# Order of the GpSimd work inside a pipeline step: second state-times-C product and the previous step's router arithmetic

A Trainium2 kernel in raw Bass, reviewed for correctness before it was run.

## The reference

~~~python
import numpy as np
import jax
import jax.numpy as jnp
def _softmax(x, axis=-1):
    return jax.nn.softmax(x, axis=axis)
def _gelu(x):
    return jax.nn.gelu(x, approximate=True)
def _silu(x):
    return jax.nn.silu(x)
def _sigmoid(x):
    return jax.nn.sigmoid(x)
def _layernorm(x, axis=-1, eps=1e-05):
    m = jnp.mean(x, axis=axis, keepdims=True)
    v = jnp.var(x, axis=axis, keepdims=True)
    return (x - m) / jnp.sqrt(v + eps)
def _scatter_add(tgt, idx, src, axis=0):
    return tgt.at[idx].add(src)
def _segment_sum(src, seg, n):
    return jax.ops.segment_sum(src, seg, n)
kernel_name = 'mk_conv_attn_hybrid_d2_conv_nchw256_r4_436eb7'
def setup_inputs(seed: int=0):
    np.random.seed(seed)
    _w = jnp.asarray
    def _rec_inputs():
        import jax
        import jax.numpy as jnp
        _gk = jax.random.key(seed)
        x = -0.0003929 + 0.9999 * jax.random.normal(jax.random.fold_in(_gk, 1), (16, 64, 16, 16), jnp.float32)
        return x
    x = _rec_inputs()
    def _L0_conv_setup():
        import jax, jax.numpy as jnp
        import numpy as np
        B, D, LP, P = (16, 64, 16, 16)
        N = 64
        F = LP * P
        HID = 128
        NODE_SLICES = {'A': (0, 32), 'B': (32, 48), 'C': (48, 64)}
        EDGE_TYPES = [('A', 'B'), ('B', 'A'), ('A', 'C'), ('C', 'A'), ('B', 'C'), ('C', 'B'), ('A', 'A'), ('B', 'B'), ('C', 'C')]
        E = len(EDGE_TYPES)
        ks = jax.random.split(jax.random.key(seed), 8)
        s = lambda fan: 1.0 / np.sqrt(fan)
        return {'x': jax.random.normal(ks[0], (B, D, LP, P), jnp.float32), 'W1': jax.random.normal(ks[1], (D, N), jnp.float32) * s(D), 'b1': jnp.zeros((N,), jnp.float32), 'Wl': jax.random.normal(ks[2], (E, F, HID), jnp.float32) * s(F), 'bl': jnp.zeros((E, HID), jnp.float32), 'Wr': jax.random.normal(ks[3], (E, F, HID), jnp.float32) * s(F), 'Wf': jax.random.normal(ks[4], (HID, F), jnp.float32) * s(HID), 'bf': jnp.zeros((F,), jnp.float32), 'W2': jax.random.normal(ks[5], (N, D), jnp.float32) * s(N), 'b2': jnp.zeros((D,), jnp.float32), 'period': P}
    _L0_conv_all = _L0_conv_setup()
    _L0_conv_in = {k: v for k, v in _L0_conv_all.items() if k in ('W1', 'b1', 'Wl', 'bl', 'Wr', 'Wf', 'bf', 'W2', 'b2')}
    del _L0_conv_all
    def _L1_attn_setup():
        import jax, jax.numpy as jnp
        import numpy as np
        B, T, D = (4, 1024, 64)
        EXPAND, D_STATE = (2, 16)
        INNER = D * EXPAND
        key = jax.random.key(seed)
        ks = jax.random.split(key, 8)
        s = 0.02
        return {'x': jax.random.normal(ks[0], (B, T, D), jnp.float32), 'W_in': jax.random.normal(ks[1], (D, 2 * INNER), jnp.float32) * s, 'b_in': jnp.zeros((2 * INNER,), jnp.float32), 'W_conv': jax.random.normal(ks[2], (INNER, INNER), jnp.float32) * s, 'b_conv': jnp.zeros((INNER,), jnp.float32), 'A_log': jax.random.normal(ks[3], (INNER, D_STATE), jnp.float32) * 0.01, 'W_bc': jax.random.normal(ks[4], (INNER, 2 * D_STATE), jnp.float32) * s, 'b_bc': jnp.zeros((2 * D_STATE,), jnp.float32), 'W_dt': jax.random.normal(ks[5], (INNER, INNER), jnp.float32) * s, 'b_dt': jnp.zeros((INNER,), jnp.float32), 'W_out': jax.random.normal(ks[6], (INNER, D), jnp.float32) * s, 'b_out': jnp.zeros((D,), jnp.float32)}
    _L1_attn_all = _L1_attn_setup()
    _L1_attn_in = {k: v for k, v in _L1_attn_all.items() if k in ('W_in', 'b_in', 'W_conv', 'b_conv', 'A_log', 'W_bc', 'b_bc', 'W_dt', 'b_dt', 'W_out', 'b_out')}
    del _L1_attn_all
    def _L1_ffn_setup():
        import jax, jax.numpy as jnp
        import numpy as np
        TOP_K = 2
        LN_EPS = 1e-05
        key = jax.random.key(seed)
        ks = jax.random.split(key, 8)
        B, S, D, E, H = (16, 256, 64, 8, 256)
        x = jax.random.normal(ks[0], (B, S, D), dtype=jnp.float32)
        Wr = jax.random.normal(ks[1], (D, E), dtype=jnp.float32) * 0.1
        br = jnp.zeros((E,), dtype=jnp.float32)
        ln_g = jnp.ones((E, D), dtype=jnp.float32)
        ln_b = jnp.zeros((E, D), dtype=jnp.float32)
        W1 = jax.random.normal(ks[2], (E, D, H), dtype=jnp.float32) * (1.0 / np.sqrt(D))
        b1 = jnp.zeros((E, H), dtype=jnp.float32)
        W2 = jax.random.normal(ks[3], (E, H, D), dtype=jnp.float32) * (1.0 / np.sqrt(H))
        b2 = jnp.zeros((E, D), dtype=jnp.float32)
        return {'x': x, 'Wr': Wr, 'br': br, 'ln_g': ln_g, 'ln_b': ln_b, 'W1': W1, 'b1': b1, 'W2': W2, 'b2': b2}
    _L1_ffn_all = _L1_ffn_setup()
    _L1_ffn_in = {k: v for k, v in _L1_ffn_all.items() if k in ('Wr', 'br', 'ln_g', 'ln_b', 'W1', 'b1', 'W2', 'b2')}
    del _L1_ffn_all
    return {'x': x, 'L0_conv_W1': _L0_conv_in['W1'], 'L0_conv_b1': _L0_conv_in['b1'], 'L0_conv_Wl': _L0_conv_in['Wl'], 'L0_conv_bl': _L0_conv_in['bl'], 'L0_conv_Wr': _L0_conv_in['Wr'], 'L0_conv_Wf': _L0_conv_in['Wf'], 'L0_conv_bf': _L0_conv_in['bf'], 'L0_conv_W2': _L0_conv_in['W2'], 'L0_conv_b2': _L0_conv_in['b2'], 'L1_attn_W_in': _L1_attn_in['W_in'], 'L1_attn_b_in': _L1_attn_in['b_in'], 'L1_attn_W_conv': _L1_attn_in['W_conv'], 'L1_attn_b_conv': _L1_attn_in['b_conv'], 'L1_attn_A_log': _L1_attn_in['A_log'], 'L1_attn_W_bc': _L1_attn_in['W_bc'], 'L1_attn_b_bc': _L1_attn_in['b_bc'], 'L1_attn_W_dt': _L1_attn_in['W_dt'], 'L1_attn_b_dt': _L1_attn_in['b_dt'], 'L1_attn_W_out': _L1_attn_in['W_out'], 'L1_attn_b_out': _L1_attn_in['b_out'], 'L1_ffn_Wr': _L1_ffn_in['Wr'], 'L1_ffn_br': _L1_ffn_in['br'], 'L1_ffn_ln_g': _L1_ffn_in['ln_g'], 'L1_ffn_ln_b': _L1_ffn_in['ln_b'], 'L1_ffn_W1': _L1_ffn_in['W1'], 'L1_ffn_b1': _L1_ffn_in['b1'], 'L1_ffn_W2': _L1_ffn_in['W2'], 'L1_ffn_b2': _L1_ffn_in['b2']}
def reference(x, L0_conv_W1, L0_conv_b1, L0_conv_Wl, L0_conv_bl, L0_conv_Wr, L0_conv_Wf, L0_conv_bf, L0_conv_W2, L0_conv_b2, L1_attn_W_in, L1_attn_b_in, L1_attn_W_conv, L1_attn_b_conv, L1_attn_A_log, L1_attn_W_bc, L1_attn_b_bc, L1_attn_W_dt, L1_attn_b_dt, L1_attn_W_out, L1_attn_b_out, L1_ffn_Wr, L1_ffn_br, L1_ffn_ln_g, L1_ffn_ln_b, L1_ffn_W1, L1_ffn_b1, L1_ffn_W2, L1_ffn_b2):
    import jax
    import jax.numpy as jnp
    def _L0_conv_ref(x, W1, b1, Wl, bl, Wr, Wf, bf, W2, b2, period):
        import jax, jax.numpy as jnp
        import numpy as np
        B, D, LP, P = (16, 64, 16, 16)
        N = 64
        F = LP * P
        HID = 128
        NODE_SLICES = {'A': (0, 32), 'B': (32, 48), 'C': (48, 64)}
        EDGE_TYPES = [('A', 'B'), ('B', 'A'), ('A', 'C'), ('C', 'A'), ('B', 'C'), ('C', 'B'), ('A', 'A'), ('B', 'B'), ('C', 'C')]
        E = len(EDGE_TYPES)
        b = x.shape[0]
        h = jnp.einsum('bdlp,dn->bnlp', x, W1) + b1[None, :, None, None]
        hf = h.reshape(b, N, -1)
        xt = {t: hf[:, lo:hi] for t, (lo, hi) in NODE_SLICES.items()}
        mu = {t: v.mean(axis=1) for t, v in xt.items()}
        contribs = {t: [] for t in NODE_SLICES}
        for i, (s_t, d_t) in enumerate(EDGE_TYPES):
            c = (mu[s_t] @ Wl[i] + bl[i])[:, None, :] + jnp.einsum('bnf,fh->bnh', xt[d_t], Wr[i])
            contribs[d_t].append(c)
        outs = []
        for t in ('A', 'B', 'C'):
            o = jnp.mean(jnp.stack(contribs[t]), axis=0)
            o = jax.nn.relu(o) @ Wf + bf
            outs.append(o)
        out = jnp.concatenate(outs, axis=1)
        out = out.reshape(b, N, -1, period)
        y = jnp.einsum('bnlp,nd->bdlp', out, W2) + b2[None, :, None, None]
        return y
    def _L1_attn_ref(x, W_in, b_in, W_conv, b_conv, A_log, W_bc, b_bc, W_dt, b_dt, W_out, b_out):
        import jax, jax.numpy as jnp
        import numpy as np
        B, T, D = (4, 1024, 64)
        EXPAND, D_STATE = (2, 16)
        INNER = D * EXPAND
        x_proj = x @ W_in + b_in
        x_main, x_gate = jnp.split(x_proj, 2, axis=-1)
        x_conv = jax.nn.silu(x_main @ W_conv + b_conv)
        A = -jnp.exp(A_log)
        x_bc = x_conv @ W_bc + b_bc
        B_proj, C_proj = jnp.split(x_bc, 2, axis=-1)
        dt = jax.nn.softplus(x_conv @ W_dt + b_dt)
        def scan_step(h, inputs):
            x_t, dt_t, B_t, C_t = inputs
            A_bar = jnp.exp(dt_t[..., None] * A)
            B_bar = dt_t[..., None] * B_t[:, None, :]
            h_new = A_bar * h + B_bar * x_t[..., None]
            y_t = (h_new * C_t[:, None, :]).sum(axis=-1)
            return (h_new, y_t)
        tm = lambda a: jnp.swapaxes(a, 0, 1)
        h0 = jnp.zeros((x.shape[0], INNER, D_STATE), x_conv.dtype)
        _, y_seq = jax.lax.scan(scan_step, h0, (tm(x_conv), tm(dt), tm(B_proj), tm(C_proj)))
        y = jnp.swapaxes(y_seq, 0, 1)
        y = y * jax.nn.silu(x_gate)
        return y @ W_out + b_out
    def _L1_ffn_ref(x, Wr, br, ln_g, ln_b, W1, b1, W2, b2):
        import jax, jax.numpy as jnp
        import numpy as np
        TOP_K = 2
        LN_EPS = 1e-05
        B, S, D = x.shape
        N = B * S
        xt = x.reshape(N, D)
        logits = xt @ Wr + br
        probs = jax.nn.softmax(logits, axis=-1)
        top_p, top_idx = jax.lax.top_k(probs, TOP_K)
        weights = top_p / top_p.sum(axis=-1, keepdims=True)
        mu = xt.mean(axis=-1, keepdims=True)
        var = ((xt - mu) ** 2).mean(axis=-1, keepdims=True)
        xn = (xt - mu) * jax.lax.rsqrt(var + LN_EPS)
        xe = xn[None, :, :] * ln_g[:, None, :] + ln_b[:, None, :]
        h = jax.nn.gelu(jnp.einsum('end,edh->enh', xe, W1) + b1[:, None, :], approximate=False)
        y = jnp.einsum('enh,ehd->end', h, W2) + b2[:, None, :]
        y_tok = jnp.transpose(y, (1, 0, 2))
        sel = jnp.take_along_axis(y_tok, top_idx[:, :, None], axis=1)
        out = (weights[:, :, None] * sel).sum(axis=1)
        return out.reshape(B, S, D)
    def _gn(v, G=32, eps=1e-05):
        B_, C_, H_, W_ = v.shape
        g = v.reshape(B_, G, C_ // G, H_, W_)
        m = jnp.mean(g, axis=(2, 3, 4), keepdims=True)
        s = jnp.var(g, axis=(2, 3, 4), keepdims=True)
        return ((g - m) / jnp.sqrt(s + eps)).reshape(v.shape)
    def _ln_c(v, eps=1e-06):
        m = jnp.mean(v, axis=1, keepdims=True)
        s = jnp.var(v, axis=1, keepdims=True)
        return (v - m) / jnp.sqrt(s + eps)
    def _ln_t(v, eps=1e-05):
        m = jnp.mean(v, axis=-1, keepdims=True)
        s = jnp.var(v, axis=-1, keepdims=True)
        return (v - m) / jnp.sqrt(s + eps)
    def _to_tokens(v):
        B_, C_, H_, W_ = v.shape
        return v.reshape(B_, C_, H_ * W_).transpose(0, 2, 1)
    def _from_tokens(t, like):
        B_, C_, H_, W_ = like.shape
        return t.transpose(0, 2, 1).reshape(B_, C_, H_, W_)
    x = x + _L0_conv_ref(_gn(x), L0_conv_W1, L0_conv_b1, L0_conv_Wl, L0_conv_bl, L0_conv_Wr, L0_conv_Wf, L0_conv_bf, L0_conv_W2, L0_conv_b2, 16)
    t = _to_tokens(x)
    t = t + _L1_attn_ref(_ln_t(t), L1_attn_W_in, L1_attn_b_in, L1_attn_W_conv, L1_attn_b_conv, L1_attn_A_log, L1_attn_W_bc, L1_attn_b_bc, L1_attn_W_dt, L1_attn_b_dt, L1_attn_W_out, L1_attn_b_out)
    t = t + _L1_ffn_ref(_ln_t(t), L1_ffn_Wr, L1_ffn_br, L1_ffn_ln_g, L1_ffn_ln_b, L1_ffn_W1, L1_ffn_b1, L1_ffn_W2, L1_ffn_b2)
    x = _from_tokens(t, x)
    return x
_drawn_inputs = setup_inputs
def setup_inputs(seed=0):
    import zlib
    import numpy as np
    out = dict(_drawn_inputs(seed))
    spreads = {'L0_conv_b1': (0.0, 0.1),
     'L0_conv_bl': (0.0, 0.1),
     'L0_conv_bf': (0.0, 0.1),
     'L0_conv_b2': (0.0, 0.1),
     'L1_attn_b_in': (0.0, 0.8),
     'L1_attn_b_conv': (0.0, 0.8),
     'L1_attn_b_bc': (0.0, 0.8),
     'L1_attn_b_dt': (0.0, 0.8),
     'L1_attn_b_out': (0.0, 2.0),
     'L1_ffn_br': (0.0, 2.0),
     'L1_ffn_ln_g': (1.0, 0.6),
     'L1_ffn_ln_b': (0.0, 0.8),
     'L1_ffn_b1': (0.0, 2.0),
     'L1_ffn_b2': (0.0, 2.0)}
    factors = {'L1_attn_W_in': 8.0,
     'L1_attn_W_conv': 8.0,
     'L1_attn_A_log': 8.0,
     'L1_attn_W_bc': 8.0,
     'L1_attn_W_dt': 8.0,
     'L1_attn_W_out': 8.0,
     'L1_ffn_Wr': 8.0,
     'L1_ffn_W1': 8.0,
     'L1_ffn_W2': 8.0}
    for name, (base, spread) in spreads.items():
        noise = np.random.default_rng([zlib.crc32(name.encode()), seed]).standard_normal(out[name].shape)
        drawn = base * np.exp(spread * noise) if base else spread * noise
        out[name] = jnp.asarray(drawn.astype(out[name].dtype))
    for name, factor in factors.items():
        out[name] = (out[name] * factor).astype(out[name].dtype)
    return out
~~~

## The kernel before

This version passed the check below.

Parts that the change does not touch are left out, as marked.

~~~python
import concourse.bass as bass
from concourse import mybir
from contextlib import ExitStack
B, D, HW = 16, 64, 256
HALF = B // 2
G = HALF
T = 2 * HW
HID, NODES, NE = 128, 64, 9
NODE = {"A": (0, 32), "B": (32, 48), "C": (48, 64)}
EDGES = [("A", "B"), ("B", "A"), ("A", "C"), ("C", "A"), ("B", "C"), ("C", "B"), ("A", "A"), ("B", "B"), ("C", "C")]
INNER, ST = 128, 16
BLK = INNER // ST
NBLK = INNER // BLK
SLOTS = NBLK // 2
CHUNKS = 4
BY_PE = (8, 9, 10, 11, 12, 13, 14, 15)
EXP, FH = 8, 256
KC = FH // 128
NROWS = EXP * KC + NE + 2 + 1 + 1 + 1 + EXP + 1 + EXP + EXP
EPS = 1e-5
R, _at = {}, 0
for _name, _n in (("b1", EXP * KC), ("bl", NE), ("b_in", 2), ("b_conv", 1), ("b_dt", 1),
# ... lines 23 to 26 left out
SEMS = """ld_x0 ld_x1 ld_rows ld_wgn ld_wr ld_wl ld_wf ld_wssm ld_ffn ld_dup
# ... lines 28 to 41 left out
def build(nc, x, cW1, cb1, Wl, bl, Wr, Wf, bf, cW2, cb2, W_in, b_in, W_conv, b_conv, A_log, W_bc, b_bc,
          W_dt, b_dt, W_out, b_out, fWr, fbr, ln_g, ln_b, W1, b1, W2, b2, out):
    fp32, f32r = mybir.dt.float32, mybir.dt.float32r
    ALU = mybir.AluOpType
    ACT = mybir.ActivationFunctionType
    AX = mybir.AxisListType.X
    dt_dram = nc.dram_tensor("dt_scratch", (2, BLK, NBLK, T), fp32, kind="Internal").ap()
    u_dram = nc.dram_tensor("u_scratch", (2, BLK, NBLK, T), fp32, kind="Internal").ap()
    ctx = ExitStack()
    with ctx:
        def sb(name, shape, dt=fp32):
            return ctx.enter_context(nc.sbuf_tensor(name, shape, dt))
        S = {n: ctx.enter_context(nc.semaphore(n)) for n in SEMS}
# ... lines 55 to 118 left out
        RING = 8
# ... lines 120 to 132 left out
        HB = 6
# ... lines 134 to 173 left out
        P = ctx.enter_context(nc.psum_tensor("P", [128, 8, 512], fp32))
        BB = 2
        XD, XA, XB, XC, YS = 3, 4, 5, 6, 7
        LAST = EXP * KC * (G - 1)
# ... lines 178 to 225 left out
            for h in range(2):
                sp_.dma_start(cW1bd[64 * h:64 * h + 64, NODES * h:NODES * h + NODES], cW1).then_inc(S["ld_wgn"], 16)
            sp_.dma_start(cb1s[:, :], rep(cb1, 0, 128)).then_inc(S["ld_wgn"], 16)
            for fh in range(2):
                sp_.dma_start(Wrs_raw[:, :, fh, :], Wr[:, 128 * fh:128 * fh + 128, :].rearrange("i f n -> f i n")).then_inc(S["ld_wr"], 16)
            for fh in range(2):
                sp_.dma_start(Wls[:, :, fh, :], Wl[:, 128 * fh:128 * fh + 128, :].rearrange("i f n -> f i n")).then_inc(S["ld_wl"], 16)
            sp_.dma_start(Wfs[:, :], Wf).then_inc(S["ld_wf"], 16)
            sp_.dma_start(bfs[:, :], rep(bf, 0, 128)).then_inc(S["ld_wf"], 16)
            def row(name, ap, off=0):
                sp_.dma_start(rows[R[name] + off:R[name] + off + ap.shape[0], 0:ap.shape[-1]], ap).then_inc(S["ld_rows"], 16)
            row("b1", b1.rearrange("e (k f) -> (e k) f", f=128))
            row("bl", bl)
            sp_.dma_start(rows[R["b_in"]:R["b_in"] + 1, :], b_in[0:INNER].unsqueeze(0)).then_inc(S["ld_rows"], 16)
            sp_.dma_start(rows[R["b_in"] + 1:R["b_in"] + 2, :].rearrange("p (q c e) -> p q c e", q=4, c=4),
                          b_in[INNER:2 * INNER].rearrange("(c q e) -> q c e", c=4, q=4).unsqueeze(0)).then_inc(S["ld_rows"], 16)
            row("b_conv", b_conv.unsqueeze(0))
            row("b_dt", b_dt.unsqueeze(0))
            sp_.dma_start(bbc[:, :], b_bc.rearrange("(a s) -> a s", a=2)).then_inc(S["ld_rows"], 16)
            for h in range(2):
                for name, ap in (("b_out", b_out.unsqueeze(0)), ("b2", b2), ("cb2", cb2.unsqueeze(0)), ("ln_g", ln_g), ("ln_b", ln_b)):
                    n = ap.shape[0]
                    sp_.dma_start(rows[R[name]:R[name] + n, 64 * h:64 * h + 64], ap).then_inc(S["ld_rows"], 16)
            sp_.wait_ge(S["k_b2"], 1)
            for h in range(2):
                for r in range(2):
                    sp_.dma_start(b2f[16 * h + EXP * r:16 * h + EXP * r + EXP, 64 * h:64 * h + 64], b2).then_inc(S["ld_b2"], 16)
            sp_.wait_ge(S["k_zero"], 8)
            for h in range(2):
                sp_.dma_start(cW2bd[64 * h:64 * h + 64, 64 * h:64 * h + 64], cW2).then_inc(S["ld_wf"], 16)
            for h in range(2):
                sp_.dma_start(W1r[64 * h:64 * h + 64, :, :], W1.rearrange("e d n -> d e n")).then_inc(S["ld_ffn"], 16)
            sp_.dma_start(W2s[:, :, :, :], W2.rearrange("e (k p) d -> p e k d", p=128)).then_inc(S["ld_dup"], 16)
            for h in range(2):
                sp_.dma_start(Wrt[64 * h:64 * h + 64, h, :], fWr).then_inc(S["ld_dup"], 16)
            sp_.dma_start(brs[:, :], rep(fbr, 0, 128)).then_inc(S["ld_dup"], 16)
            for g in range(2):
                sp_spread(sp_, g, g % 2)
            for g in range(2, G):
                sp_spread(sp_, g, g % 2)
                sp_out(sp_, g - 2, g % 2)
            sp_out(sp_, G - 2, 0)
            sp_out(sp_, G - 1, 1, (0,))
            sp_.wait_ge(S["out_sem"], 32 * G)
        def step_input(eng, by, g, p):
            eng.wait_ge(S["sp_ln"], g + 1)
            eng.wait_ge(S["sp_relu"], g + 1)
            since(eng, "dt_out", 16 * (g - 1))
            since(eng, "dlo", g - 1)
            by.tensor_tensor(dts[:, p, :], rl[:, :], sp[:, :], ALU.add).then_inc(S["dt"], 1)
            eng.wait_ge(S["dt"], g + 1)
            by.tensor_tensor(u[:, :], dts[:, p, :], xc[:, p, :], ALU.mult).then_inc(S["u"], 1)
        def pool_restart(eng, g, c):
            if 4 * c not in BY_PE:
                since(eng, f"dt_in{c}", loads(c, g))
            gp.memset(av[:, 4 * c:4 * c + 4, :].rearrange("p m (h f) -> p m h f", h=2)[:, :, :, 0:1], 0.0).then_inc(S["col0"], 1)
        def pool_slot(eng, g, p, n):
            eng.wait_ge(S["scan"], SLOTS * g + n + 1)
            if n == 0:
                eng.wait_ge(S["cs"], g + 1)
            at = (SLOTS * g + n) % RING
            gp.tensor_tensor(hs[:, at, :, :], hs[:, at, :, :],
                             rep(Cs[:, p, :], 1, 2), ALU.mult).then_inc(S["cm"], 1)
        def pool_pair(eng, g, p, r):
            eng.wait_ge(S["me"], EXP * g + 2 * r + 2)
            if r == 0:
                since(eng, "out_sem", 32 * g)
                eng.wait_ge(S["bt"], g + 1)
                prev = t1[:, p:p + 2, :]
            else:
                eng.wait_ge(S["acc"], EXP * g + 2 * r)
                prev = acc[:, :, :]
            at = 2 * (r % 2)
            done = gp.tensor_tensor(acc[:, :, :], prev, mes[:, at:at + 2, :], ALU.add)
            if r < EXP // 2 - 1:
                done.then_inc(S["acc"], 2)
            else:
                done.then_inc(S["acc"], 1)
                eng.wait_ge(S["acc"], EXP * g + EXP - 1)
                gp.tensor_tensor(acc[:, 0, :], acc[:, 0, :], acc[:, 1, :], ALU.add).then_inc(S["acc"], 1)
        def pool_dlo(eng, g):
            eng.wait_ge(S["dhi"], g + 1)
            gp.tensor_tensor(D2[0:64, :], dts[64:128, g % 2, :], D2[64:128, :], ALU.subtract).then_inc(S["dlo"], 1)
        def pool_x2(eng, g):
            eng.wait_ge(S["xn2"], 2 * (g + 1))
            since(eng, "f1", EXP * KC * g)
            eng.wait_ge(S["u"], so_far(g, 3))
            eng.wait_ge(S["cm"], SLOTS * (g + 1) + 1)
            for h in range(2):
                q = slice(64 * h, 64 * h + 64)
                gp.tensor_copy(X2[q, HW * h:HW * h + HW], xn[q, :]).then_inc(S["xh2"], 1)
            for h in range(2):
                q, o = slice(64 * h, 64 * h + 64), slice(64 - 64 * h, 128 - 64 * h)
                eng.wait_ge(S["xh2"], 2 * g + h + 1)
                low = gp.tensor_tensor(X2[o, HW * h:HW * h + HW], xn[q, :], X2[q, HW * h:HW * h + HW], ALU.subtract)
            low.then_inc(S["xl2"], 1)
        def pool_router(eng, g):
            eng.wait_ge(S["xl2"], g + 1)
            eng.wait_ge(S["o2"], g + 1)
            gp.tensor_tensor(rt[:, 3], rt[:, 2], rep(rv[:, 2], 2, EXP), ALU.mult).then_inc(S["num"], 1)
            eng.wait_ge(S["num"], g + 1)
            gp.tensor_tensor(rt[:, 4], rt[:, 3], rt[:, 1], ALU.add).then_inc(S["wt"], 1)
            eng.wait_ge(S["wt"], g + 1)
            eng.wait_ge(S["rden"], g + 1)
            gp.tensor_tensor(rt[:, 5], rt[:, 4], rep(rv[:, 5], 2, EXP), ALU.mult).then_inc(S["wn"], 1)
            eng.wait_ge(S["wn"], g + 1)
            w4 = rt[:, 5].rearrange("p (q h) e -> p q h e", h=2)
            since(eng, "wtr", 2 * g)
            gp.tensor_copy(vv[:, :, :, 0, :].bitcast(f32r), w4).then_inc(S["vhi"], 1)
            eng.wait_ge(S["vhi"], g + 1)
            gp.tensor_tensor(vv[:, :, :, 1, :], w4, vv[:, :, :, 0, :], ALU.subtract).then_inc(S["vlo"], 1)
        @block.gpsimd
        def _(eng):
            gp.memset(cW1bd[:, :], 0.0).then_inc(S["k_cw1"], 1)
            gp.memset(b2f[:, :], 0.0).then_inc(S["k_b2"], 1)
            gp.memset(ident[:, :], 0.0).then_inc(S["k_zero"], 1)
            gp.memset(avg_m[:, :], 0.0).then_inc(S["k_zero"], 1)
            gp.memset(cW2bd[:, :], 0.0).then_inc(S["k_zero"], 1)
            gp.memset(Wrt[:, :, :], 0.0).then_inc(S["k_zero"], 1)
            gp.memset(pair_m[:, :], 0.5).then_inc(S["k_zero"], 1)
            gp.memset(gsel[:, :], 1.0).then_inc(S["k_zero"], 1)
            gp.memset(selWf[:, :, :, :], 0.0).then_inc(S["k_zero"], 1)
            gp.memset(selS[:, :, :], 0.0).then_inc(S["k_zero"], 1)
            gp.memset(bhl[:, :].bitcast(fp32), 0.0).then_inc(S["bhl"], 1)
            gp.memset(ones[:, :].bitcast(fp32), 1.0).then_inc(S["bhl"], 1)
            gp.memset(wT[:, :].bitcast(fp32), 0.0).then_inc(S["k_wt"], 1)
            gp.memset(Wzs[:, :, :], 0.0).then_inc(S["k_zero"], 1)
            gp.memset(Wgs[:, :, :], 0.0).then_inc(S["k_zero"], 1)
            eng.wait_ge(S["k_zero"], 10)
            for h in range(2):
                gp.memset(avg_m[64 * h:64 * h + 64, 64 * h:64 * h + 64], 1.0 / D).then_inc(S["k_misc"], 1)
            eng.wait_ge(S["k_misc"], 2)
            gp.affine_select(out=ident[:, :], in_=ident[:, :], compare_op=ALU.not_equal, fill=1.0, base=0,
                             pattern=[[-1, 128]], channel_multiplier=1).then_inc(S["k_ident"], 1)
            pv = pair_m[:, :].rearrange("p (a b) -> p a b", b=2)
            gp.affine_select(out=pv, in_=pv, compare_op=ALU.is_ge, fill=0.0, base=0,
                             pattern=[[-2, 64], [0, 2]], channel_multiplier=1).then_inc(S["k_sel"], 1)
            gp.affine_select(out=gsel[:, :], in_=gsel[:, :], compare_op=ALU.is_ge, fill=0.0, base=0,
                             pattern=[[-BLK, NBLK]], channel_multiplier=1).then_inc(S["k_sel"], 1)
            gp.affine_select(out=selWf[:, :, :, :], in_=selWf[:, :, :, :], compare_op=ALU.not_equal, fill=1.0, base=0,
                             pattern=[[-1, EXP], [-2 * EXP, 2], [0, 64]], channel_multiplier=1).then_inc(S["k_sel"], 1)
            eng.wait_ge(S["k_sel"], 3)
            gp.affine_select(out=pv, in_=pv, compare_op=ALU.is_ge, fill=0.0, base=1,
                             pattern=[[2, 64], [0, 2]], channel_multiplier=-1).then_inc(S["k_sel"], 1)
            gp.affine_select(out=gsel[:, :], in_=gsel[:, :], compare_op=ALU.is_ge, fill=0.0, base=BLK - 1,
                             pattern=[[BLK, NBLK]], channel_multiplier=-1).then_inc(S["k_sel"], 1)
            gp.affine_select(out=selWf[:, :, :, :], in_=selWf[:, :, :, :], compare_op=ALU.not_equal, fill=1.0, base=-EXP,
                             pattern=[[-1, EXP], [-2 * EXP, 2], [0, 64]], channel_multiplier=1).then_inc(S["k_sel"], 1)
            gp.memset(epst[:, :], EPS).then_inc(S["k_misc"], 1)
            gp.memset(eps2t[:, :], EPS * EPS).then_inc(S["k_misc"], 1)
            gp.memset(onet[:, :], 1.0).then_inc(S["k_misc"], 1)
            for e in range(EXP):
                gp.memset(rank[:, :, e:e + 1], float(EXP - e)).then_inc(S["k_misc"], 1)
            eng.wait_ge(S["k_ident"], 1)
            gp.tensor_tensor(cen_m[:, :], ident[:, :], avg_m[:, :], ALU.subtract).then_inc(S["k_misc"], 1)
            for k, m in enumerate(BY_PE):
                gp.tensor_tensor(selD[:, k, :].rearrange("p (s e) -> p s e", e=BLK), rep(ident[:, BLK * k:BLK * k + BLK], 1, ST),
                                 rep(ident[:, BLK * m:BLK * m + BLK], 1, ST), ALU.add).then_inc(S["k_seld"], 1)
            for m in range(4):
                gp.tensor_copy(sel0[:, m, :].rearrange("p (s e) -> p s e", e=BLK),
                               rep(ident[:, BLK * m:BLK * m + BLK], 1, ST)).then_inc(S["k_sel0"], 1)
            eng.wait_ge(S["ld_wr"], 32)
            for ti, t in enumerate("ABC"):
                e0, e1, e2 = node_edges(t)
                gp.tensor_tensor(Wrsum[:, ti], Wrs_raw[:, e0], Wrs_raw[:, e1], ALU.add).then_inc(S["wrs_ready"], 1)
            eng.wait_ge(S["wrs_ready"], 3)
            for ti, t in enumerate("ABC"):
                gp.tensor_tensor(Wrsum[:, ti], Wrsum[:, ti], Wrs_raw[:, node_edges(t)[2]], ALU.add).then_inc(S["wrs_ready"], 1)
            eng.wait_ge(S["ld_ffn"], 32)
            eng.wait_ge(S["cols_ev"], 1)
            gp.tensor_tensor(W1g[:, :, :], W1r[:, :, :], rep(cols[:, R["ln_g"]:R["ln_g"] + EXP], 2, FH),
                             ALU.mult).then_inc(S["ffn_g"], 1)
            eng.wait_ge(S["ffn_h"], 1)
            gp.tensor_tensor(W1L[:, :, :], W1g[:, :, :], W1H[:, :, :], ALU.subtract).then_inc(S["ffn_l"], 1)
            eng.wait_ge(S["ld_b2"], 64)
            gp.tensor_copy(b2h[:, 0, :], b2f[:, :]).then_inc(S["b2r"], 1)
            eng.wait_ge(S["b2r"], 1)
            gp.tensor_tensor(b2h[:, 1, :], b2f[:, :], b2h[:, 0, :], ALU.subtract).then_inc(S["b2r"], 1)
            eng.wait_ge(S["res_ready"], 4)
            pool_restart(eng, 0, 2)
            pool_restart(eng, 0, 3)
            pool_restart(eng, 0, 0)
            eng.wait_ge(S["col0"], 3)
            pool_dlo(eng, 0)
            def body(i, p, nxt, nxt2, prev):
                q = 1 - p
                def weighted(lo):
                    if prev is not None:
                        pool_pair(eng, prev, q, lo // 2)
                if i == 0:
                    eng.wait_ge(S["dlo"], 1)
                pool_slot(eng, i, p, 0)
                if i == 0:
                    pool_restart(eng, 0, 1)
                if i == 0:
                    pool_slot(eng, i, p, 1)
                if nxt is not None:
                    step_input(eng, gp, nxt, q)
                if prev is not None:
                    pool_x2(eng, prev)
                    pool_router(eng, prev)
                if i > 0:
                    pool_slot(eng, i, p, 1)
                pool_slot(eng, i, p, 2)
                pool_slot(eng, i, p, 3)
                pool_slot(eng, i, p, 4)
                weighted(0)
                pool_slot(eng, i, p, 5)
                weighted(2)
                if nxt is not None:
                    eng.wait_ge(S["cm"], SLOTS * i + 6)
                    if prev is not None:
                        eng.wait_ge(S["acc"], EXP * prev + 4)
                    pool_dlo(eng, nxt)
                    eng.wait_ge(S["dlo"], nxt + 1)
                pool_slot(eng, i, p, 6)
                if nxt is not None and i > 0:
                    pool_restart(eng, nxt, 0)
                    pool_restart(eng, nxt, 1)
                weighted(4)
                if nxt is not None:
                    pool_slot(eng, i, p, 7)
                if nxt is not None and i == 0:
                    pool_restart(eng, nxt, 0)
                    pool_restart(eng, nxt, 1)
                weighted(6)
            for i in range(G):
                body(i, i % 2, i + 1 if i + 1 < G else None, i + 2 if i + 2 < G else None, i - 1 if i > 0 else None)
            eng.wait_ge(S["xn2"], 2 * G)
            eng.wait_ge(S["f1"], LAST)
            gp.tensor_copy(X2[0:64, 0:HW], xn[0:64, :]).then_inc(S["xh2"], 1)
            pool_router(eng, G - 1)
        def act_lnA1(eng, g, bank=XD):
            eng.wait_ge(S["cen1"], g + 1)
            since(eng, "var1", g)
            a_.activation(sq[:, :], P[:, bank, 0:HW], ACT.Square).then_inc(S["sq1"], 1)
        def act_lnA2(eng, g, bank=XD):
            eng.wait_ge(S["var1"], g + 1)
            since(eng, "xn1", g)
            a_.activation(rs[:, :], P[:, bank, HW:T], ACT.Ln, bias=epst[:, 0:1]).then_inc(S["ln1"], 1)
            eng.wait_ge(S["ln1"], g + 1)
            a_.activation(rs[:, :], rs[:, :], ACT.Exp, scale=-0.5).then_inc(S["rs1"], 1)
        def act_siluz(eng, g):
            eng.wait_ge(S["z_mm"], g + 1)
            since(eng, "c_rep_mm", g - 1)
            since(eng, "b_mm", g - 1)
            since(eng, "u", g - 1)
            if g < 2:
                a_.activation(xc[:, g % 2, :], P[:, XA, :], ACT.Silu, bias=bz[:, 0:1]).then_inc(S["xc"], 1)
            else:
                eng.wait_ge(S["g_mm"], g + 1)
                a_.activation(xc[:, g % 2, :].rearrange("p (h f) -> p h f", h=2), P[:, XA:XB + 1, 0:HW], ACT.Silu, bias=bz[:, 0:1]).then_inc(S["xc"], 1)
        def act_silug(eng, g):
            eng.wait_ge(S["g_mm"], g + 1)
            since(eng, "yg", g - 2)
            if g < 2:
                a_.activation(sg[:, g % 3, :], P[:, (XC, YS)[g], :], ACT.Silu, bias=cols[:, R["b_in"] + 1:R["b_in"] + 2]).then_inc(S["sg"], 1)
            else:
                a_.activation(sg[:, g % 3, :].rearrange("p (h f) -> p h f", h=2), P[:, XA:XB + 1, HW:T], ACT.Silu, bias=cols[:, R["b_in"] + 1:R["b_in"] + 2]).then_inc(S["sg"], 1)
        def act_abs(eng, g):
            eng.wait_ge(S["dtz_mm"], g + 1)
            since(eng, "dt", g)
            a_.activation(sp[:, :], P[:, XA, :], ACT.Abs, bias=cols[:, R["b_dt"]:R["b_dt"] + 1]).then_inc(S["sp_abs"], 1)
        def act_softplus(eng, g):
            eng.wait_ge(S["sp_abs"], g + 1)
            a_.activation(sp[:, :], sp[:, :], ACT.Exp, scale=-1.0).then_inc(S["sp_exp"], 1)
            eng.wait_ge(S["sp_exp"], g + 1)
            a_.activation(sp[:, :], sp[:, :], ACT.Ln, bias=onet[:, 0:1]).then_inc(S["sp_ln"], 1)
        def act_c(eng, g, p, bank=YS):
            eng.wait_ge(S["c_rep_mm"], g + 1)
            since(eng, "cm", SLOTS * (g - 1))
            a_.activation(Cs[:, p, :], P[:, bank, :], ACT.Identity, bias=bbcol[:, 1:2]).then_inc(S["cs"], 1)
        def act_dhi(eng, g):
            eng.wait_ge(S["dt"], g + 1)
            since(eng, "dt_pe", len(BY_PE) * g)
            a_.activation(D2[64:128, :], dts[64:128, g % 2, :], ACT.Copy).then_inc(S["dhi"], 1)
        def act_decay(eng, g, *blocks):
            for m in blocks:
                steps = av[:, m, :].rearrange("p (h f) -> p h f", h=2)[:, :, 1:HW]
                if m in BY_PE:
                    eng.wait_ge(S["dt_pe"], len(BY_PE) * g + BY_PE.index(m) + 1)
                    since(eng, "scan", SLOTS * (g - 1) + m // 2 + 1)
                    dt_of = P[:, (YS, XA)[m % 2], :].rearrange("p (h f) -> p h f", h=2)[:, :, 1:HW]
                elif g == 0 and m < 4:
                    eng.wait_ge(S["pdt"], m + 1)
                    dt_of = P[:, (YS, XB)[m % 2], :].rearrange("p (h f) -> p h f", h=2)[:, :, 1:HW]
                else:
                    if m % 4 == 0:
                        eng.wait_ge(S[f"dt_in{m // 4}"], loads(m // 4, g))
                    dt_of = steps
                a_.activation(steps, dt_of, ACT.Exp, scale=Aneg[:, m:m + 1]).then_inc(S["aexp"], 1)
        def act_lnF1(eng, g):
            eng.wait_ge(S["cen2"], g + 1)
            since(eng, "var2", g)
            since(eng, "vt", g)
            a_.activation(sq2[:, :], P[:, XB, 0:HW], ACT.Square).then_inc(S["sq2"], 1)
        def act_rs2(eng, g):
            eng.wait_ge(S["vt"], g + 1)
            a_.activation(rv[:, 6], P[:, XC, 4 * EXP:4 * EXP + 4], ACT.Ln, bias=epst[:, 0:1]).then_inc(S["ln2"], 1)
        def act_rq(eng, g):
            a_.activation(rqs[:, :], P[:, XB, HW:T], ACT.Ln, scale=1.0 + EPS, bias=eps2t[:, 0:1]).then_inc(S["lnq"], 1)
        def act_rs2_exp(eng, g):
            eng.wait_ge(S["ln2"], g + 1)
            a_.activation(rv[:, 7], rv[:, 6], ACT.Exp, scale=-0.5).then_inc(S["rs2"], 1)
        def act_rq_exp(eng, g):
            eng.wait_ge(S["lnq"], g + 1)
            a_.activation(rqs[:, :], rqs[:, :], ACT.Exp, scale=-0.5).then_inc(S["rq"], 1)
        def act_lnF2(eng, g):
            eng.wait_ge(S["var2"], g + 1)
            since(eng, "dd", g)
            since(eng, "xn2", 2 * g)
            since(eng, "xh2", 2 * g)
            act_rq(eng, g)
            act_rq_exp(eng, g)
            act_rs2(eng, g)
            act_rs2_exp(eng, g)
        def act_router(eng, g):
            eng.wait_ge(S["dd"], g + 1)
            a_.activation(chances, rt[:, 0], ACT.Exp).then_inc(S["ex"], 1)
        def act_wt(eng, g):
            eng.wait_ge(S["wtr"], 2 * (g + 1))
            since(eng, "wb_mm", EXP * g)
            eng.wait_ge(S["k_wt"], 1)
            a_.activation(wT[0:32, :], P[0:32, XC, 0:HW], ACT.Copy).then_inc(S["wtc"], 1)
        def act_bias(eng, g):
            eng.wait_ge(S["bt_mm"], g + 1)
            since(eng, "acc", EXP * (g - 1) + 2)
            a_.activation(t1[:, 1, :], P[:, XC, HW:T], ACT.Copy).then_inc(S["bt"], 1)
        def act_wb(eng, g, r):
            eng.wait_ge(S["wb_mm"], EXP * g + 2 * r + 2)
            if r == 0:
                since(eng, "me", EXP * g)
            a_.activation(wbs[:, 2 * r:2 * r + 2, :].rearrange("p e f -> p (e f)"), P[:, YS, :], ACT.Copy).then_inc(S["wb"], 1)
        def act_gelu(eng, g, p):
            for r in (2 * p, 2 * p + 1):
                eng.wait_ge(S["f1"], EXP * KC * g + r + 1)
                since(eng, "f2", EXP * KC * g + max(r + 1 - HB, 0))
                a_.activation(hb[:, r % HB, :], P[:, F1_BANK[r], :], ACT.Gelu, bias=b1c[:, r:r + 1]).then_inc(S["gl"], 1)
        def act_gelut(eng, r):
            eng.wait_ge(S["f1"], LAST + r + 1)
            if r == 0:
                eng.wait_ge(S["bm"], SLOTS * G)
            if r >= 8:
                eng.wait_ge(S["f2"], LAST + r - 7)
            a_.activation(ub[:, r % 8, :], P[:, LAST_F1[r % 4], :], ACT.Gelu, bias=b1c[:, r:r + 1]).then_inc(S["gl"], 1)
        def act_wbt(eng, n):
            eng.wait_ge(S["wb_mm"], EXP * (G - 1) + 2 * n + 2)
            if n == 0:
                eng.wait_ge(S["me"], EXP * (G - 1))
            a_.activation(wbs[:, 2 * n:2 * n + 2, :].rearrange("p e f -> p (e f)"), P[:, (YS, BB)[n % 2], :], ACT.Copy).then_inc(S["wb"], 1)
        @block.scalar
        def _(eng):
            for ap, src, sem in ((Wcv[:, :], W_conv, "ld_wssm"), (Als[:, :], A_log, "ld_wssm"), (Wins[0:64, :], W_in, "ld_wssm"),
                                 (Wins[64:128, :], W_in, "ld_wssm"), (Wbcs[:, :], W_bc, "ld_wssm"), (Wdts[:, :], W_dt, "ld_wssm"),
                                 *((Wouts[32 * q:32 * q + 32, :], W_out.rearrange("(c q e) n -> q c e n", c=4, q=4)[q], "ld_wssm") for q in range(4))):
                eng.dma_start(ap, src).then_inc(S[sem], 16)
            a_.preload_act_table_set("natural_log_exp_and_others")
            eng.wait_ge(S["k_misc"], 4)
            eng.wait_ge(S["gn_var"], 1)
            a_.activation(gvar[:, :], P[:, 0, 2 * HALF:3 * HALF], ACT.Ln, bias=epst[:, 0:1]).then_inc(S["gn_ln"], 1)
            eng.wait_ge(S["gn_ln"], 1)
            a_.activation(grs[:, :], gvar[:, :], ACT.Exp, scale=-0.5).then_inc(S["gn_rs"], 1)
            eng.wait_ge(S["prep1"], 4)
            eng.wait_ge(S["wmt_ev"], 2)
            a_.activation(Aexp[:, :], P[:, 7, 192:192 + NBLK], ACT.Exp).then_inc(S["a_exp"], 1)
            eng.wait_ge(S["r_add"], 3)
            for b in (0, HALF // 2):
                part = rT[:, :, :].rearrange("p (h b) n -> p h b n", h=2)[:, :, b:b + HALF // 2, :]
                a_.activation(part, part, ACT.Relu, scale=1.0 / 3.0).then_inc(S["r_ready"], 1)
            eng.wait_ge(S["ffn_g"], 1)
            a_.activation(W1H[:, :, :], W1g[:, :, :], ACT.Copy).then_inc(S["ffn_h"], 1)
            def body(i, p, nxt, nxt2, prev):
                q = 1 - p
                act_decay(eng, i, *((4, 5, 6, 7) if i > 0 else (6, 7)))
                if i == 0:
                    step_out(eng, 1, 1)
                act_decay(eng, i, 8, 9)
                if prev is not None:
                    act_lnF1(eng, prev)
                act_decay(eng, i, 10)
                if prev is not None:
                    act_lnF2(eng, prev)
                act_decay(eng, i, 11)
                if nxt2 is not None:
                    act_lnA1(eng, nxt2)
                act_decay(eng, i, 12)
                if prev is not None:
                    act_router(eng, prev)
                act_decay(eng, i, 13)
                if nxt2 is not None:
                    act_lnA2(eng, nxt2)
                act_decay(eng, i, 14, 15)
                if prev is None:
                    act_dhi(eng, nxt)
                    act_c(eng, nxt, q, YS)
                if prev is not None:
                    a_.preload_act_table_set("gelu_and_others")
                    for n in range(EXP):
                        act_gelu(eng, prev, n)
                        if n == 4 and nxt is not None:
                            act_dhi(eng, nxt)
                        if n == 1:
                            act_wt(eng, prev)
                        if n == 2:
# ... lines 630 to 690 left out
        MIXED = (XA, XB, 0, 1)
# ... lines 692 to 1377 left out
_INS = [('x', 'x'), ('L0_conv_W1', 'cW1'), ('L0_conv_b1', 'cb1'), ('L0_conv_Wl', 'Wl'), ('L0_conv_bl', 'bl'),
# ... lines 1379 to 1384 left out
def kernel(**inputs):
# ... lines 1386 to 1391 left out
    for name, short in _INS:
        a = _np.ascontiguousarray(inputs[name])
        arrays[f"in_{name}"] = a
        args[short] = nc.dram_tensor(f"in_{name}", a.shape, _mybir.dt.from_np(a.dtype), kind="ExternalInput").ap()
    args["out"] = nc.dram_tensor("out_0", (B, D, 16, 16), _mybir.dt.float32, kind="ExternalOutput").ap()
# ... lines 1397 to 1400 left out
~~~

## The change

In every step after the first, GpSimd prepares the previous step's FFN input, does the previous step's router weights, and multiplies scan states by C for the current step. The router arithmetic has to wait for the top-2 results from VectorE, which arrive well into the step. The edit issues the second scan product before the router, so that GpSimd does ready work during that wait and TensorE gets that product sooner. Operands and semaphore increments stay the same.

~~~diff
--- before.py
+++ after.py
@@ -422,11 +422,12 @@
                 if nxt is not None:
                     step_input(eng, gp, nxt, q)
                 if prev is not None:
                     pool_x2(eng, prev)
-                    pool_router(eng, prev)
                 if i > 0:
                     pool_slot(eng, i, p, 1)
+                if prev is not None:
+                    pool_router(eng, prev)
                 pool_slot(eng, i, p, 2)
                 pool_slot(eng, i, p, 3)
                 pool_slot(eng, i, p, 4)
                 weighted(0)
~~~

## The check

The check is the build for the chip, then a run in the instruction-level simulator with its race detector on. The run must end, and the outputs must be finite and agree with the reference within bounds. The ways it can end:

A. it passes
B. a data race: two accesses to the same memory (SBUF, PSUM or DRAM) that nothing orders, a PSUM bank conflict among them
C. a semaphore race: a wait that different increments can meet, or an increment or clear that is not ordered with a wait and can change what the wait sees
D. deadlock or hang: instructions wait on each other for ever, whether the build finds the cycle, the simulator stops, or the run times out
E. NaN or inf turns up in an output or on the way
F. wrong values: finite, but they differ from the reference by more than the check allows
G. a read of memory that was never written or still holds another tile's data, or an access out of bounds
H. the build refuses the kernel: no space, an operand or instruction that the hardware rules do not allow, or a check of the builder such as low-precision accumulation
I. the chip stops the program with an error

## The review, before the run

The edit swaps two GpSimd blocks for i = 1..7: `pool_router(eng, prev)` and `pool_slot(eng, i, p, 1)`. At i = 0 `prev` is None and slot 1 is issued earlier, so that trip is unchanged.

**Deadlock, the main risk.** The router now sits behind `eng.wait_ge(S["scan"], SLOTS * g + n + 1)`. At i = 1 this is scan >= 10. A cycle needs VectorE, before scan 10, to wait for something the router yields (`num`, `wt`, `wn`, `vlo`, or TensorE's `wtr`).
- ACT issues decay blocks 4 to 7 first in the body when i > 0, so blocks 0 to 3, which feed slots 0 and 1, were issued before the body.
- The col0 restarts of chunks 0 and 1 for the next step are issued by GpSimd in the previous body.
- The router needs `o2`, which follows `ex`. ACT issues that only after decay 12, which belongs to slot 6.
- VectorE would have to sit through decays 4 to 12 before scanning slot 1 for the cycle to close. Its program is not shown, so this is inferred.
- - `pool_x2` stays ahead of slot 1, so the FFN still gets X2 without a new dependency.

**Counts.** `cm` rises once per slot, in the same slot order.
- At i = 1, slot 0 makes it 9 and `pool_x2` waits for SLOTS*(0+1)+1 = 9. Slot 1 makes it 10.
- The drain before `pool_dlo` waits for SLOTS*1+6 = 14, after slot 5. Both waits are met by the same instructions as before.
- `num`, `wt`, `wn`, `vhi` and `vlo` still rise once per router call.

**hs and Cs.** Slot 1 rewrites hs[:, 1] in place, since RING = SLOTS = 8. The scan wait orders the VectorE write before it, and the scan itself has to respect the earlier TensorE read. Cs was ordered by the `cs` wait in slot 0 on the same queue. Neither ordering used the router.

**Router buffers.** `rt`, `rv` and `vv` are disjoint from hs and Cs by name. The router keeps its own waits on `xl2`, `o2`, `num`, `wt`, `rden`, `wn`, `wtr` and `vhi`.

**Lost implied orderings.** Previously cm = 8i+2 also implied that the router's waits had passed, `xl2` >= i among them. Now only cm >= 8i+3 implies that. A consumer that took slot 1's `cm` as proof that the router was ready would now race. The visible consumers use direct semaphores: `act_wt` waits for `wtr` and `act_gelu` for `f1`. The TensorE waits on `xl2` and `vlo` are not shown.

**Missing drain after pool_x2.** The place that deserves the least trust is the join between `pool_x2` and slot 1.
- The low-part subtractions read one 64-partition half and write the other. The `xl2` wait that followed them is the router's first line, so slot 1 may now start while they run.
- The file drains around `pool_dlo` in the same way (`eng.wait_ge(S["dlo"], nxt + 1)`).
- The Trainium skill's GPSIMD Engine Reference says that consecutive Pool instructions do not synchronise the eight cores. That matters when the later one reads partitions another core wrote.
- Slot 1 touches only hs and Cs, while the subtractions touch only xn and X2, so no bytes are shared. The first subtraction already runs into the second with no wait on its own completion.

**Shapes, dtypes, numerics, space.** No operand, access pattern or allocation changes. The arithmetic is identical, so values change only through a missed ordering. No PSUM access is involved, since GpSimd has none here.

Chances: A 0.66, B 0.11, C 0.04, D 0.12, E 0.005, F 0.03, G 0.01, H 0.02, I 0.005.

Forecast: A.

## The result

The version failed with a data race.

~~~text
RaceCondition: Serialization hazard (Pool instruction with Q7 core 0 reading SBUF partitions 64-79 then Pool instruction with Q7 core 4 reading SBUF partitions 64-79): the earlier instruction is Pool instruction #88 and engine Pool is only synchronized with Pool instructions through #86 when the current instruction issues; two Q7 cores both reading, or both writing, the same 16 SBUF partitions at the same time can corrupt data and hang the Pool engine (seen on trn2 hardware). Make the Pool engine wait for the earlier instruction's completion before it issues the current one.
Earlier instruction:
I-387 :  PL TensorTensor wait:S[xh2]>=2 out=[dt.float32r@X2_set+256:[[512, 64], [1, 256]]] in=[dt.float32@xn_set+16384:[[256, 64], [1, 256]], dt.float32r@X2_set+33024:[[512, 64], [1, 256]]] op=AluOpType.subtract  update:S[xl2]++1
Current instruction:
I-389 :  PL TensorTensor wait:S[scan]>=10 out=[dt.float32@hs_set+1024:[[8192, 128], [1, 1024]]] in=[dt.float32@hs_set+1024:[[8192, 128], [1, 1024]], dt.float32@Cs_set+512:[[1024, 128], [0, 2], [1, 512]]] op=AluOpType.mult  update:S[cm]++1
~~~

## The repair

A later version passed the same check. Against the failing version:

~~~diff
--- before.py
+++ after.py
@@ -417,18 +417,19 @@
                 pool_slot(eng, i, p, 0)
                 if i == 0:
                     pool_restart(eng, 0, 1)
                 if i == 0:
                     pool_slot(eng, i, p, 1)
                 if nxt is not None:
                     step_input(eng, gp, nxt, q)
                 if prev is not None:
                     pool_x2(eng, prev)
+                    eng.wait_ge(S["xl2"], prev + 1)
                 if i > 0:
                     pool_slot(eng, i, p, 1)
                 if prev is not None:
                     pool_router(eng, prev)
                 pool_slot(eng, i, p, 2)
                 pool_slot(eng, i, p, 3)
                 pool_slot(eng, i, p, 4)
                 weighted(0)
                 pool_slot(eng, i, p, 5)
~~~

## Why

The fault is between two GpSimd instructions that now follow each other without a completion wait. They share no bytes. They share SBUF partitions, read by different Q7 cores.

**The earlier instruction.** I-387 is the second subtraction in `pool_x2`, with h = 1, so q is 64:128 and o is 0:64. Its operand `xn_set+16384` is 64 rows of 256, so it starts at partition 64. `X2_set+33024` is 64·512 + 256, which is partition 64, column 256. The output `X2_set+256` starts at partition 0. The instruction therefore reads partitions 64–127 and writes 0–63. The tool assigns the reading of 64–79 to Q7 core 0: these are the first 16 of the partitions that the instruction reads.

**The current instruction.** I-389 waits for `S[scan]>=10`, which is SLOTS·1 + 1 + 1, so it is slot 1 of trip i = 1. The offset `hs_set+1024` agrees, since (8 + 1) % 8 = 1. It covers all 128 partitions in place, so core 4 reads 64–79 as its own slice.

**Why the two can overlap.** The h = 1 subtraction waits for `xh2` >= 2·0 + 1 + 1 = 2, which the second `tensor_copy` supplies. By program order the two copies are #85 and #86 and the subtractions #87 and #88. This matches "only synchronized with Pool instructions through #86". `pool_slot` then waits only for `scan`, which GpSimd does not raise in the code shown. Nothing makes GpSimd wait for #88, so core 0 may still be reading 64–79 for it when core 4 begins slot 1 on them.

**Why the earlier version passed.** There `pool_router` came straight after `pool_x2`, and its first line is `eng.wait_ge(S["xl2"], g + 1)`. `xl2` is raised by #88, so that line also drained GpSimd before the next full-width instruction. Moving the router behind slot 1 took the drain along with it. At i = 0 `prev` is None, so i = 1 is the first trip where this can happen. Trips 2 to 7 have the same order, but the tool stopped at the first pair.

**Why the two subtractions do not clash.** #87 reads 0–63 and writes 64–127, and #88 does the reverse. So neither pair of reads nor pair of writes falls on the same partitions from two cores.

**The repair.** The one added line is `eng.wait_ge(S["xl2"], prev + 1)` after `pool_x2(eng, prev)`. At i = 1 it waits for 1, which #88 raises on completion, so slot 1 cannot issue before #88 is done. This is the wait the message asks for, so it removes the overlap rather than hiding it. The new order of slot 1 and router stays, so that order was not the fault in itself. The router's own `xl2` wait remains and is already met when reached.

**Not settled.** #87 is also beyond #86. By the same arithmetic its core 0 writes 64–79, which core 4 writes in slot 1, yet the message names only #88. #87 raises no semaphore. The passing run shows that the checker accepts the `xl2` wait as covering it.

## On a chip

The tool message says that two Q7 cores both reading, or both writing, the same 16 partitions at once can corrupt data and hang the Pool engine, as seen on trn2 hardware, so harm on a chip is possible when the two overlap in time. This rests on that message. The Trainium skill's GPSIMD Engine Reference supports the overlap, since consecutive Pool instructions do not hold the cores together, but its stated harm is stale reads of another core's writes, which does not occur here.

## The review in hindsight

The review found the exact place: "the low-part subtractions read one 64-partition half and write the other. The `xl2` wait that followed them is the router's first line, so slot 1 may now start while they run." It then closed the suspicion with "so no bytes are shared", and forecast A with 0.11 on B. The unchecked assumption was that two GpSimd instructions conflict only through shared bytes.

The printed code argued against that. Among the waits at the head of `pool_x2` are those on `u` and `cm`, which GpSimd itself raises in `body` and which concern none of the bytes in `xn` or `X2`. `pool_dlo`, which also reads 64:128 and writes 0:64, is preceded in `body` by a `cm` wait and followed by `eng.wait_ge(S["dlo"], nxt + 1)`, although `pool_slot` uses neither D2 nor dts. The review noticed that pattern without asking what it protects.

Its other comfort, "The first subtraction already runs into the second with no wait on its own completion", compares two instructions whose cores read opposite halves. Slot 1 covers all 128 partitions, so the comparison does not carry over.

## What to carry to other kernels

When a GpSimd instruction reads one set of partitions and writes another, treat it as needing a completion wait or an explicit drain between it and any earlier or later GpSimd instruction, adjacent or not, in which another core reads the same partitions that it reads or writes the same partitions that it writes, even when the tensors are different. Work out per instruction which partitions each core reads and which it writes, because disjoint bytes do not settle it. When a block is moved, list the waits at its head: one of them may have been the drain for the block in front, and if it was, that wait must be left behind or repeated there.
